# A change to a kernel

A Trainium2 kernel in Tile for eight cores. Each change is traced through the code before it is run; then its result is given, and at the end why.

## The inputs

From the reference program:

~~~python
kernel_name = 'mk_hybrid_d1_jaxref_r4_1ec242'
~~~

The reference program's inputs, by name, type and shape, before any split over the cores:

~~~text
L0_attn_a_x: bfloat16 [16, 512, 256]
L0_attn_a_w_qkv: bfloat16 [256, 768]
L0_attn_a_b_qkv: bfloat16 [768]
L0_attn_a_w_out: bfloat16 [256, 256]
L0_attn_a_b_out: bfloat16 [256]
L0_attn_b_Wq: bfloat16 [256, 512]
L0_attn_b_bq: bfloat16 [512]
L0_attn_b_Wk: bfloat16 [256, 512]
L0_attn_b_bk: bfloat16 [512]
L0_attn_b_Wv: bfloat16 [256, 512]
L0_attn_b_bv: bfloat16 [512]
L0_attn_b_Wg: bfloat16 [256, 512]
L0_attn_b_bg: bfloat16 [512]
L0_attn_b_Wo: bfloat16 [512, 256]
L0_attn_b_bo: bfloat16 [256]
L0_ffn_Wg: bfloat16 [16, 256]
L0_ffn_bias_corr: bfloat16 [16]
L0_ffn_W1: bfloat16 [16, 128, 256]
L0_ffn_W2: bfloat16 [16, 256, 128]
L0_ffn_Ws1: bfloat16 [256, 256]
L0_ffn_Ws2: bfloat16 [256, 256]
~~~

## The kernel

This version passes the check below.

~~~python
import concourse.bass as bass
import concourse.tile as tile
from concourse import mybir
BF = mybir.dt.bfloat16
F32 = mybir.dt.float32
ACTF = mybir.ActivationFunctionType
ALU = mybir.AluOpType
AX = mybir.AxisListType
NB = 2
S = 512
T = 4
D = 256
NH = 16
E = 16
EPS = 1e-5
CWE = 4
LAG = 4
GB = (((0, 0, 256), (1, 128, 128)), ((0, 256, 256), (1, 256, 256), (2, 256, 256), (3, 384, 128)))
LB = (((0, 192, 0), (1, 192, 192)), ((2, 192, 128), (3, 128, 0)))
LO = (0, 256, 640, 512)
PTG = 3 * 7168
BAT = (PTG, 32768)
CWO = 36864
def columns(blocks):
    at, c = {}, 0
    for j, q, n in blocks:
        at[j] = c
        c += n
    return at, c
def input_shard_spec():
    return {"L0_attn_a_x": (("core_a", "core_b", "hbm"), None, None)}
class K:
    def nt(self, pool):
        n = "mm" if pool is self.mm else "acc" if pool is self.accp else "fh"
        return dict(name=n + "ps", tag=n)
def setup(tc, k, ins):
    nc = tc.nc
    c = k.const
    k.xin = c.tile([128, NB, T, D], BF, name="xin")
    wqkv = c.tile([128, 2, 768], BF, name="wqkv")
    xv = ins["L0_attn_a_x"].rearrange("b (t p) d -> b p t d", p=128)
    nc.sync.dma_start(out=k.xin[:, 0], in_=xv[0])
    nc.scalar.dma_start(out=wqkv[:], in_=ins["L0_attn_a_w_qkv"].rearrange("(k p) n -> p k n", p=128))
    nc.sync.dma_start(out=k.xin[:, 1], in_=xv[1])
    k.ident = c.tile([128, 128], BF, name="ident")
    nc.gpsimd.memset(k.ident[:], 0.0)
    nc.gpsimd.affine_select(
        out=k.ident[:], in_=k.ident[:], compare_op=ALU.not_equal, fill=1.0,
        base=0, pattern=[[-1, 128]], channel_multiplier=1,
    )
    k.mhalf = c.tile([128, T], F32, name="mhalf")
    nc.gpsimd.memset(k.mhalf[:], -0.5)
    k.band = c.tile([128, 192], BF, name="band")
    nc.gpsimd.memset(k.band[:], 1.0)
    nc.gpsimd.affine_select(
        out=k.band[:], in_=k.band[:], compare_op=ALU.is_ge, fill=0.0, base=0,
        pattern=[[1, 192]], channel_multiplier=-1,
    )
    nc.gpsimd.affine_select(
        out=k.band[:], in_=k.band[:], compare_op=ALU.is_ge, fill=0.0, base=64,
        pattern=[[-1, 192]], channel_multiplier=1,
    )
    k.band2 = c.tile([128, 320], BF, name="band2")
    nc.vector.tensor_copy(out=k.band2[:, 0:128], in_=k.band[:, 0:128])
    nc.vector.tensor_copy(out=k.band2[:, 128:320], in_=k.band[:])
    bqkv = ins["L0_attn_a_b_qkv"]
    qkb = c.tile([128, 8], BF, name="qkb")
    nc.vector.memset(qkb[:], 0.0)
    src = bqkv[0:512].rearrange("(qk t g d) -> g d (qk t)", qk=2, t=4, g=4)
    with nc.allow_non_contiguous_dma("small bias"):
        for g in range(4):
            for r in range(2):
                nc.sync.dma_start(out=qkb[32 * g + 16 * r:32 * g + 16 * r + 16, :], in_=src[g])
    k.qkb = c.tile([128, 8], F32, name="qkbf")
    nc.vector.tensor_scalar(out=k.qkb[:, 0:4], in0=qkb[:, 0:4], scalar1=0.125, scalar2=None, op0=ALU.mult)
    nc.vector.tensor_copy(out=k.qkb[:, 4:8], in_=qkb[:, 4:8])
    k.wq = c.tile([128, 2, 512], BF, name="wqpad")
    k.wk = c.tile([128, 2, 512], BF, name="wkpad")
    for kk in range(2):
        for dst, o, sc in ((k.wk, 256, 1.0), (k.wq, 0, 0.125)):
            nc.scalar.activation(
                out=dst[:, kk].rearrange("p (h r d) -> p h r d", r=2, d=16),
                in_=wqkv[:, kk, o:o + 256].rearrange("p (h d) -> p h d", d=16).unsqueeze(2).to_broadcast([128, NH, 2, 16]),
                func=ACTF.Copy, scale=sc,
            )
    k.wv = wqkv
    k.va = [c.tile([128, T, NH, 17], BF, name=f"va{b}") for b in range(NB)]
    for b in range(NB):
        nc.vector.memset(k.va[b][:].rearrange("p t h d -> p (t h) d")[:, :, 16:17], 1.0)
    k.pt = [k.ov.tile([128, 4, 896], BF, name=f"ptl{n}", offset=n * 7168) for n in range(3)]
    for p in k.pt:
        for j in range(3):
            nc.vector.memset(p[:, :, LO[j] + 192:LO[j] + 256], 0.0)
def setup2(tc, k, ins):
    nc = tc.nc
    c = k.const
    bqkv = ins["L0_attn_a_b_qkv"]
    k.lt = c.tile([128, 4, 4], F32, name="ltm")
    nc.gpsimd.memset(k.lt[:], 1.0)
    nc.gpsimd.affine_select(
        out=k.lt[:], in_=k.lt[:], compare_op=ALU.is_gt, fill=0.0, base=0,
        pattern=[[1, 4], [-1, 4]], channel_multiplier=0,
    )
    k.wout = c.tile([128, 2, D], BF, name="wout")
    nc.sync.dma_start(out=k.wout[:], in_=ins["L0_attn_a_w_out"].rearrange("(k p) n -> p k n", p=128))
    boutb = c.tile([128, D], BF, name="boutb")
    nc.sync.dma_start(out=boutb[:], in_=ins["L0_attn_a_b_out"].partition_broadcast(128))
    bvc = c.tile([128, 2], BF, name="bvc")
    with nc.allow_non_contiguous_dma("small bias"):
        nc.sync.dma_start(out=bvc[:], in_=bqkv[512:768].rearrange("(k p) -> p k", p=128))
    bvb = c.tile([128, 2, 128], BF, name="bvb")
    nc.vector.tensor_copy(out=bvb[:], in_=bvc[:].unsqueeze(2).to_broadcast([128, 2, 128]))
    ps = k.fh.tile([128, 512], F32, name="fhps", tag="fh")
    for kk in range(2):
        nc.tensor.matmul(ps[:, 0:D], lhsT=bvb[:, kk, :], rhs=k.wout[:, kk, :], start=kk == 0, stop=kk == 1)
    k.b1 = c.tile([128, D], F32, name="b1")
    nc.vector.tensor_tensor(out=k.b1[:], in0=ps[:, 0:D], in1=boutb[:], op=ALU.add)
    k.res = [k.resp.tile([128, T, D], F32, name=f"resA{b}", tag="x", bufs=5) for b in range(NB)]
    for b in range(NB):
        nc.gpsimd.tensor_tensor(
            out=k.res[b][:], in0=k.xin[:, b],
            in1=k.b1[:].unsqueeze(1).to_broadcast([128, T, D]), op=ALU.add,
        )
    yield
def setup_ffn(tc, k, ins):
    nc = tc.nc
    c = k.const
    w1n = k.ov.tile([128, 18, D], BF, name="w1n", offset=CWO)
    nc.sync.dma_start(out=w1n[:, 0:16, :], in_=ins["L0_ffn_W1"].rearrange("e i h -> i e h"))
    nc.sync.dma_start(out=w1n[:, 16:18, :], in_=ins["L0_ffn_Ws1"].rearrange("(e i) h -> i e h", e=2))
    w2n = k.ov.tile([128, 18, 2, 128], BF, name="w2n", offset=CWO + 9216)
    for m in range(2):
        nc.sync.dma_start(
            out=w2n[:, 0:16, m, :],
            in_=ins["L0_ffn_W2"].rearrange("e (m p) i -> m p e i", p=128)[m],
        )
    for m in range(2):
        nc.sync.dma_start(
            out=w2n[:, 16:18, m, :],
            in_=ins["L0_ffn_Ws2"].rearrange("(m p) (e i) -> m p e i", p=128, e=2)[m],
        )
    wgn = k.stage.tile([16, D], BF, name="wgn")
    nc.sync.dma_start(out=wgn[:], in_=ins["L0_ffn_Wg"])
    ecb = c.tile([128, E], BF, name="ecb")
    nc.sync.dma_start(out=ecb[:], in_=ins["L0_ffn_bias_corr"].partition_broadcast(128))
    k.ecb = c.tile([128, E], F32, name="ecbf")
    nc.vector.tensor_copy(out=k.ecb[:], in_=ecb[:])
    k.wg = c.tile([128, 2, E], BF, name="wgT")
    ps = k.fh.tile([128, 1024], BF, name="fhps", tag="fh")
    for kk in range(2):
        nc.tensor.transpose(ps[:, kk * 16:(kk + 1) * 16], wgn[:, kk * 128:(kk + 1) * 128], k.ident[0:16, 0:16])
    nc.vector.tensor_copy(out=k.wg[:].rearrange("p k e -> p (k e)"), in_=ps[:, 0:32])
    k.w1 = c.tile([128, 18, 2, 128], BF, name="w1T")
    k.w2 = c.tile([128, 18, 2, 128], BF, name="w2T")
    n = 0
    order = [4, 0, 1, 2, 3]
    for g in order:
        e0, ne = g * 4, (4 if g < 4 else 2)
        for dst, src in ((k.w1, w1n), (k.w2, w2n)):
            ps = k.fh.tile([128, 8, 128], BF, name="fhps", tag="fh")
            for e in range(ne):
                for kk in range(2):
                    s = src[:, e0 + e, kk * 128:(kk + 1) * 128] if src is w1n else src[:, e0 + e, kk, :]
                    nc.tensor.transpose(ps[:, e * 2 + kk, :], s, k.ident[:])
            o = dst[:, e0:e0 + ne].rearrange("p e k i -> p (e k) i")
            if n % 2 == 0:
                nc.scalar.copy(out=o, in_=ps[:, 0:2 * ne])
            else:
                nc.vector.tensor_copy(out=o, in_=ps[:, 0:2 * ne])
            n += 1
            yield
def setup_b(tc, k, ins):
    nc = tc.nc
    c = k.const
    wn = {}
    for nm in ("Wq", "Wk", "Wv", "Wg"):
        pool = k.stage if nm in ("Wq", "Wk") else c
        wn[nm] = pool.tile([128, 2, 512], BF, name="b" + nm)
        nc.sync.dma_start(out=wn[nm][:], in_=ins["L0_attn_b_" + nm].rearrange("(k p) n -> p k n", p=128))
    k.bwv, k.bwg = wn["Wv"], wn["Wg"]
    k.bwo = c.tile([128, 4, D], BF, name="bWo")
    nc.sync.dma_start(out=k.bwo[:], in_=ins["L0_attn_b_Wo"].rearrange("(k p) n -> p k n", p=128))
    cols = k.stage.tile([128, 3, 4], BF, name="bcols")
    with nc.allow_non_contiguous_dma("small bias"):
        for n, nm in enumerate(("bq", "bk", "bg")):
            nc.sync.dma_start(out=cols[:, n, :], in_=ins["L0_attn_b_" + nm].rearrange("(d p) -> p d", p=128))
    k.bg = c.tile([128, 4], F32, name="bbg")
    nc.vector.tensor_scalar(out=k.bg[:], in0=cols[:, 2, :], scalar1=0.5, scalar2=None, op0=ALU.mult)
    k.bv = c.tile([128, 512], BF, name="bbv")
    nc.gpsimd.memset(k.bv[:], 0.0)
    nc.sync.dma_start(out=k.bv[0:1, :], in_=ins["L0_attn_b_bv"].rearrange("(o n) -> o n", o=1))
    bo = c.tile([128, D], BF, name="bbo")
    nc.sync.dma_start(out=bo[:], in_=ins["L0_attn_b_bo"].partition_broadcast(128))
    k.bo = bo
    wT = {}
    for nm in ("Wq", "Wk"):
        wT[nm] = k.stage.tile([128, 4, 2, 128], BF, name="T" + nm)
        ps = k.fh.tile([128, 8, 128], BF, name="fhps", tag="fh")
        for d in range(4):
            for kk in range(2):
                nc.tensor.transpose(ps[:, d * 2 + kk, :], wn[nm][:, kk, d * 128:(d + 1) * 128], k.ident[:])
        nc.scalar.copy(out=wT[nm][:].rearrange("p d k i -> p (d k) i"), in_=ps[:])
        yield
    k.M = c.tile([128, 2, D], BF, name="bM")
    for m in range(2):
        ps = k.fh.tile([128, 512], F32, name="fhps", tag="fh")
        for d in range(4):
            nc.tensor.matmul(
                ps[:, 0:D], lhsT=wT["Wq"][:, d, m, :], rhs=wT["Wk"][:, d].rearrange("p k i -> p (k i)"),
                start=d == 0, stop=d == 3,
            )
        nc.vector.tensor_copy(out=k.M[:, m, :], in_=ps[:, 0:D])
        yield
    k.u = c.tile([128, 2], F32, name="bu")
    k.w = c.tile([128, 2, 128], BF, name="bw")
    k.c0 = c.tile([128, 1], F32, name="bc0")
    bqb = k.stage.tile([128, 4, 128], BF, name="bqb")
    nc.vector.tensor_copy(out=bqb[:], in_=cols[:, 0, :].unsqueeze(2).to_broadcast([128, 4, 128]))
    for dst, nm, bcol in ((k.u, "Wk", 0), (k.w, "Wq", 1)):
        for m in range(2):
            ps = k.fh.tile([128, 512], F32, name="fhps", tag="fh")
            for d in range(4):
                nc.tensor.matmul(ps[:, 0:1], lhsT=wT[nm][:, d, m, :], rhs=cols[:, bcol, d:d + 1], start=d == 0, stop=d == 3)
            if nm == "Wk":
                nc.vector.tensor_copy(out=dst[:, m:m + 1], in_=ps[:, 0:1])
            else:
                nc.vector.tensor_copy(out=dst[:, m, :], in_=ps[:, 0:1].to_broadcast([128, 128]))
    ps = k.fh.tile([128, 512], F32, name="fhps", tag="fh")
    for d in range(4):
        nc.tensor.matmul(ps[:, 0:1], lhsT=bqb[:, d, :], rhs=cols[:, 1, d:d + 1], start=d == 0, stop=d == 3)
    nc.vector.tensor_copy(out=k.c0[:], in_=ps[:, 0:1])
    k.ones = c.tile([128, 128], BF, name="ones")
    nc.gpsimd.memset(k.ones[:], 1.0)
    k.row0 = c.tile([128, 128], BF, name="row0")
    nc.gpsimd.memset(k.row0[:], 0.0)
    nc.gpsimd.memset(k.row0[0:1, :], 1.0)
    k.cmask = c.tile([128, 128], BF, name="cmask")
    nc.gpsimd.memset(k.cmask[:], 0.0)
    nc.gpsimd.affine_select(
        out=k.cmask[:], in_=k.cmask[:], compare_op=ALU.is_ge, fill=-1e30, base=0,
        pattern=[[-1, 128]], channel_multiplier=1,
    )
def layernorm(tc, k, src, h, hT, dve=False, pool=None):
    nc = tc.nc
    pool = pool or k.mm
    nt = src.shape[1]
    st = k.small.tile([128, nt, 6], F32, name="lnst")
    mv = k.small.tile([128, nt, 2], F32, name="lnmv")
    for t in range(nt):
        nc.vector.bn_stats(out=st[:, t, :], in_=src[:, t, :])
        nc.vector.bn_aggr(out=mv[:, t, :], in_=st[:, t, :])
    ve = k.small.tile([128, nt], F32, name="lnve")
    nc.gpsimd.tensor_scalar(out=ve[:], in0=mv[:, :, 1], scalar1=EPS, scalar2=None, op0=ALU.add)
    rs = k.small.tile([128, nt], F32, name="lnrs")
    nc.gpsimd.tensor_tensor(out=rs[:], in0=ve[:], in1=k.mhalf[:, 0:nt], op=ALU.pow)
    ps = pool.tile([128, 2, nt * 128], BF, **k.nt(pool))
    for t in range(nt):
        nc.vector.tensor_scalar(
            out=h[:, t, :], in0=src[:, t, :], scalar1=mv[:, t, 0:1], scalar2=rs[:, t:t + 1],
            op0=ALU.subtract, op1=ALU.mult,
        )
        for kk in range(2):
            nc.tensor.transpose(ps[:, kk, t * 128:(t + 1) * 128], h[:, t, kk * 128:(kk + 1) * 128], k.ident[:])
    (nc.vector.tensor_copy if dve else nc.scalar.copy)(out=hT, in_=ps[:])
def attn_a_qkv(tc, k, b):
    nc = tc.nc
    early = k.accp if b else k.mm
    h = k.act.tile([128, T, D], BF, name="h")
    hT = k.act.tile([128, 2, 512], BF, name="hT")
    layernorm(tc, k, k.xin[:, b], h, hT[:], dve=b > 0, pool=early)
    yield
    qT = k.act.tile([128, 4, 512], BF, name="qT", tag="a4b")
    kT = k.act.tile([128, 4, 512], BF, name="kT", tag="a4a")
    va = k.va[b]
    for hg in range(4):
        for dst, w, n in ((kT, k.wk, 4), (qT, k.wq, 0)):
            ps = early.tile([128, 512], F32, **k.nt(early))
            for kk in range(2):
                nc.tensor.matmul(
                    ps[:], lhsT=w[:, kk, hg * 128:(hg + 1) * 128], rhs=hT[:, kk, :], start=kk == 0, stop=kk == 1
                )
            bias = k.qkb[:, n + hg:n + hg + 1]
            if n:
                nc.vector.tensor_scalar(out=dst[:, hg, :], in0=ps[:], scalar1=bias, scalar2=None, op0=ALU.add)
            else:
                nc.scalar.activation(out=dst[:, hg, :], in_=ps[:], func=ACTF.Identity, bias=bias)
        yield
        if hg == 0:
            for t2 in range(2):
                ps = early.tile([128, 2, D], F32, **k.nt(early))
                for t in range(2):
                    for kk in range(2):
                        tt = t2 * 2 + t
                        nc.tensor.matmul(
                            ps[:, t, :], lhsT=hT[:, kk, tt * 128:(tt + 1) * 128], rhs=k.wv[:, kk, 512:768],
                            start=kk == 0, stop=kk == 1,
                        )
                nc.vector.tensor_copy(
                    out=va[:, 2 * t2:2 * t2 + 2, :, 0:16], in_=ps[:].rearrange("p t (h d) -> p t h d", d=16)
                )
            yield
    return qT, kT
def attn_a(tc, k, b, hf, qk, x1):
    nc = tc.nc
    qT, kT = qk.out
    va = k.va[b]
    cx = k.act.tile([128, 2, D], BF, name="cx")
    pt = {}
    def scores(hg):
        if hg:
            banks = (LB[hf],)
            dst = k.pt[hg - 1]
        else:
            at, w = columns(GB[hf])
            banks = [[(j, n, at[j]) for j, q, n in GB[hf]]]
            if w > 512:
                banks = [banks[0][0:2], banks[0][2:]]
            dst = k.ov.tile([128, 4, w], BF, name="ptg", tag="ptg", bufs=2, offset=PTG)
        pt[hg] = dst
        for bank in banks:
            c0 = min(o for _, _, o in bank)
            w = sum(n for _, n, _ in bank)
            for hp in range(2):
                ps2 = [k.mm.tile([128, 512], F32, name="mmps", tag="mm") for _ in range(2)]
                for j, n, o in bank:
                    q = max(j * 128, hf * 256) if hg == 0 else j * 128
                    for hh in range(2):
                        g = hp * 2 + hh
                        r = slice(32 * g, 32 * g + 32)
                        nc.tensor.matmul(
                            ps2[hh][:, o - c0:o - c0 + n], lhsT=kT[r, hg, j * 128:(j + 1) * 128],
                            rhs=qT[r, hg, q:q + n], start=True, stop=True,
                            tile_position=(32 * g, 0),
                        )
                for hh in range(2):
                    g, ps = hp * 2 + hh, ps2[hh]
                    if hg == 0:
                        nc.scalar.activation(out=dst[:, g, c0:c0 + w], in_=ps[:, 0:w], func=ACTF.Exp)
                    elif hf == 0:
                        nc.scalar.activation(
                            out=dst[:, g, 0:512].rearrange("p (j n) -> p j n", j=2)[:, :, 0:192],
                            in_=ps[:, 0:384].rearrange("p (j n) -> p j n", j=2), func=ACTF.Exp,
                        )
                    else:
                        nc.scalar.activation(out=dst[:, g, 512:832], in_=ps[:, 0:320], func=ACTF.Exp)
                yield
        if hg == 0:
            for j in (2 * hf, 2 * hf + 1):
                v = dst[:, :, at[j]:at[j] + 128]
                nc.gpsimd.affine_select(
                    out=v, in_=v, compare_op=ALU.is_ge, fill=0.0, base=0,
                    pattern=[[0, 4], [1, 128]], channel_multiplier=-1,
                )
        elif hf == 0:
            for g2 in range(2):
                v = dst[:, 2 * g2:2 * g2 + 2, 0:512].rearrange("p h (j n) -> p h j n", j=2)[:, :, :, 0:192]
                nc.vector.tensor_tensor(
                    out=v, in0=v, in1=k.band[:].unsqueeze(1).unsqueeze(1).to_broadcast([128, 2, 2, 192]), op=ALU.mult
                )
        else:
            eng = nc.gpsimd if hg == 2 else nc.vector
            v = dst[:, :, 512:832]
            eng.tensor_tensor(
                out=v, in0=v, in1=k.band2[:].unsqueeze(1).to_broadcast([128, 4, 320]), op=ALU.mult
            )
    def values(hgs):
        ps = k.mm.tile([128, 512], F32, name="mmps", tag="mm")
        for n, hg in enumerate(hgs):
            for i2 in range(2):
                i = 2 * hf + i2
                for g in range(4):
                    if hg:
                        cols = [(i, LO[i])] + ([(i - 1, LO[i - 1] + 128)] if i else [])
                    else:
                        at, _ = columns(GB[hf])
                        cols = [(j, at[j] + i * 128 - max(j * 128, hf * 256)) for j in range(i + 1)]
                    c0 = ((n * 4 + g) * 2 + i2) * 17
                    for m, (j, o) in enumerate(cols):
                        nc.tensor.matmul(
                            ps[:, c0:c0 + 17], lhsT=pt[hg][:, g, o:o + 128], rhs=va[:, j, 4 * hg + g, :],
                            start=m == 0, stop=m == len(cols) - 1,
                        )
        nh = 4 * len(hgs)
        pv = ps[:, 0:nh * 34].rearrange("p (h i d) -> p h i d", i=2, d=17)
        rl = k.small.tile([128, nh, 2, 1], F32, name="rl")
        nc.vector.reciprocal(out=rl[:], in_=pv[:, :, :, 16:17])
        h0 = 4 * hgs[0]
        nc.vector.tensor_tensor(
            out=cx[:, :, h0 * 16:(h0 + nh) * 16].rearrange("p i (h d) -> p h i d", d=16),
            in0=pv[:, :, :, 0:16], in1=rl[:].to_broadcast([128, nh, 2, 16]), op=ALU.mult,
        )
    yield from scores(0)
    yield from scores(1)
    yield from scores(2)
    values((0, 1))
    yield
    yield from scores(3)
    values((2, 3))
    yield
    cps = k.mm.tile([128, 2, 256], BF, name="mmps", tag="mm")
    for i in range(2):
        for kk in range(2):
            nc.tensor.transpose(cps[:, kk, i * 128:(i + 1) * 128], cx[:, i, kk * 128:(kk + 1) * 128], k.ident[:])
    cT = k.act.tile([128, 2, 256], BF, name="cT")
    nc.scalar.copy(out=cT[:], in_=cps[:])
    ps = k.mm.tile([128, 2, D], F32, name="mmps", tag="mm")
    for t in range(2):
        for kk in range(2):
            nc.tensor.matmul(
                ps[:, t, :], lhsT=cT[:, kk, t * 128:(t + 1) * 128], rhs=k.wout[:, kk, :],
                start=kk == 0, stop=kk == 1,
            )
    sl = slice(2 * hf, 2 * hf + 2)
    nc.vector.tensor_tensor(out=x1[:, sl, :], in0=ps[:], in1=k.res[b][:, sl, :], op=ALU.add)
def router(tc, k, hT, T, pool):
    nc = tc.nc
    v = nc.vector
    sm = k.small
    ps = pool.tile([128, 512], F32, **k.nt(pool))
    for t in range(T):
        for kk in range(2):
            nc.tensor.matmul(
                ps[:, t * E:(t + 1) * E], lhsT=hT[:, kk, t * 128:(t + 1) * 128], rhs=k.wg[:, kk, :],
                start=kk == 0, stop=kk == 1,
            )
    s = sm.tile([128, T, E], F32, name="rs")
    nc.scalar.activation(out=s[:].rearrange("p t e -> p (t e)"), in_=ps[:, 0:T * E], func=ACTF.Exp, scale=-1.0)
    v.tensor_scalar(out=s[:], in0=s[:], scalar1=1.0, scalar2=None, op0=ALU.add)
    v.reciprocal(out=s[:], in_=s[:])
    c = sm.tile([128, T, E], F32, name="rc")
    v.tensor_tensor(out=c[:], in0=s[:], in1=k.ecb[:].unsqueeze(1).to_broadcast([128, T, E]), op=ALU.add)
    c4 = c[:].rearrange("p t (g x) -> p (t g) x", x=4)
    pr = sm.tile([128, T * 4, 6], F32, name="rpr")
    v.tensor_tensor(out=pr[:, :, 0:3], in0=c4[:, :, 0:3], in1=c4[:, :, 1:4], op=ALU.add)
    v.tensor_tensor(out=pr[:, :, 3:5], in0=c4[:, :, 0:2], in1=c4[:, :, 2:4], op=ALU.add)
    v.tensor_tensor(out=pr[:, :, 5:6], in0=c4[:, :, 0:1], in1=c4[:, :, 3:4], op=ALU.add)
    gs = sm.tile([128, T, 4], F32, name="rgs")
    v.tensor_reduce(out=gs[:].rearrange("p t g -> p (t g)"), in_=pr[:], axis=AX.X, op=ALU.max)
    ga = gs[:].unsqueeze(3).to_broadcast([128, T, 4, 4])
    gb = gs[:].unsqueeze(2).to_broadcast([128, T, 4, 4])
    ls = sm.tile([128, T, 4, 8], F32, name="rls")
    v.tensor_tensor(out=ls[:, :, :, 4:8], in0=gb, in1=ga, op=ALU.is_equal)
    v.tensor_tensor(out=ls[:, :, :, 0:4], in0=gb, in1=ga, op=ALU.is_gt)
    v.tensor_tensor(out=ls[:, :, :, 4:8], in0=ls[:, :, :, 4:8], in1=k.lt[:].unsqueeze(1).to_broadcast([128, T, 4, 4]), op=ALU.mult)
    gm = sm.tile([128, T * 4], F32, name="rgm")
    v.tensor_reduce(out=gm[:], in_=ls[:].rearrange("p t a b -> p (t a) b"), axis=AX.X, op=ALU.add)
    arr = sm.tile([128, T, 20], F32, name="rarr")
    v.memset(arr[:, :, 16:20], -3e38)
    v.scalar_tensor_tensor(
        out=arr[:, :, 0:16].rearrange("p t (g x) -> p t g x", x=4),
        in0=gm[:].rearrange("p (t g) -> p t g", g=4).unsqueeze(3).to_broadcast([128, T, 4, 4]), scalar=1.5,
        in1=c[:].rearrange("p t (g x) -> p t g x", x=4), op0=ALU.is_lt, op1=ALU.mult,
    )
    m8 = sm.tile([128, T, 8], F32, name="rm8")
    for t in range(T):
        v.max(out=m8[:, t, :], in_=arr[:, t, 0:16])
    v.memset(m8[:, :, 4:8], -3e38)
    rp = sm.tile([128, T, 20], F32, name="rrp")
    for t in range(T):
        v.match_replace(out=rp[:, t, :], in_to_replace=m8[:, t, :], in_values=arr[:, t, :], imm_value=1e30)
    w = sm.tile([128, T, E], F32, name="rw")
    sw = sm.tile([128, T], F32, name="rsw")
    for t in range(T):
        v.scalar_tensor_tensor(
            out=w[:, t, :], in0=rp[:, t, 0:16], scalar=1e29, in1=s[:, t, :], op0=ALU.is_ge, op1=ALU.mult,
            accum_out=sw[:, t:t + 1],
        )
    v.tensor_scalar(out=sw[:], in0=sw[:], scalar1=1e-20, scalar2=0.4, op0=ALU.add, op1=ALU.mult)
    v.reciprocal(out=sw[:], in_=sw[:])
    cw = sm.tile([128, T, E], BF, name="rcw")
    v.tensor_tensor(out=cw[:], in0=w[:], in1=sw[:].unsqueeze(2).to_broadcast([128, T, E]), op=ALU.mult)
    for t in range(T):
        nc.tensor.matmul(ps[0:E, t * 128:(t + 1) * 128], lhsT=cw[:, t, :], rhs=k.ident[:], start=True, stop=True)
    cwT = sm.tile([16, T * 128], BF, name="rcwT")
    v.tensor_copy(out=cwT[:], in_=ps[0:E, 0:T * 128])
    dr = k.dram.tile([16, T * 128], BF, name="cwd")
    nc.sync.dma_start(out=dr[:], in_=cwT[:])
    ne = CWE * 4 // T
    out = []
    for q in range(E // ne):
        cwb = k.ov.tile([128, ne, T * 128], BF, name="cwb", tag="cwb", bufs=6, offset=CWO)
        nc.sync.dma_start(
            out=cwb[:].rearrange("p e t -> p (e t)"),
            in_=dr[ne * q:ne * (q + 1), :].rearrange("e t -> (e t)").partition_broadcast(128),
        )
        out.append(cwb)
    return out
def ffn_pre(tc, k, x, tiles, pool=None):
    t0, nt = tiles
    with tc.high_priority():
        h = k.act.tile([128, nt, D], BF, name="hf")
        hT = k.act.tile([128, 2, nt * 128], BF, name="hTf", bufs=3)
        layernorm(tc, k, x[:, t0:t0 + nt, :], h, hT[:], pool=pool)
        cwb = router(tc, k, hT, nt, pool or k.mm)
    ne = CWE * 4 // nt
    def half(n):
        q0 = n * 256
        def weights(ep):
            q, e0 = divmod(2 * ep, ne)
            return cwb[q][:, e0:e0 + 2, q0:q0 + 256]
        return hT[:, :, q0:q0 + 256], weights
    return [half(n) for n in range(nt // 2)]
def ffn(tc, k, x, hf, pre, y=None, sink=None, last=False):
    nc = tc.nc
    hT, weights = pre
    order = [8] + list(range(8))
    acc = k.accp.tile([128, 2, D], F32, name="accps", tag="acc")
    hid = {}
    def up(n):
        ep = order[n]
        r = hid[n] = k.hid.tile([128, 2, 256], BF, name="hr")
        ps = k.fh.tile([128, 2, 256], F32, name="fhps", tag="fh")
        for e in range(2):
            for kk in range(2):
                nc.tensor.matmul(
                    ps[:, e], lhsT=k.w1[:, ep * 2 + e, kk, :], rhs=hT[:, kk], start=kk == 0, stop=kk == 1
                )
        nc.scalar.activation(out=r[:], in_=ps[:], func=ACTF.Relu)
        if n % 4 == 3:
            nc.scalar.activation(out=r[:], in_=r[:], func=ACTF.Square)
        else:
            eng = nc.gpsimd if n % 3 == 2 else nc.vector
            eng.tensor_tensor(out=r[:], in0=r[:], in1=r[:], op=ALU.mult)
    def down(n, ts=(0, 1)):
        ep, r = order[n], hid[n]
        if ep != 8 and 0 in ts:
            nc.vector.tensor_tensor(out=r[:], in0=r[:], in1=weights(ep), op=ALU.mult)
        for t in ts:
            for e in range(2):
                nc.tensor.matmul(
                    acc[:, t, :], lhsT=r[:, e, t * 128:(t + 1) * 128],
                    rhs=k.w2[:, ep * 2 + e].rearrange("p m h -> p (m h)"),
                    start=(n == 0 and e == 0 and t == 0), stop=(n == 8 and e == 1),
                    skip_group_check=True,
                )
    if last:
        for n in range(9 + LAG):
            if n < 9:
                up(n)
            if n >= LAG:
                down(n - LAG, (0,))
            yield
        for t in range(2):
            if t:
                for n in range(9):
                    down(n, (1,))
            yh = k.resp.tile([128, D], BF, name="yt", tag="xo", bufs=4)
            nc.vector.tensor_tensor(out=yh[:], in0=acc[:, t, :], in1=x[:, 2 * hf + t, :], op=ALU.add)
            sink(t, yh)
        return
    for n in range(9 + LAG):
        if n < 9:
            up(n)
        if n >= LAG:
            down(n - LAG)
        yield
    sl = slice(2 * hf, 2 * hf + 2)
    if sink is None:
        nc.vector.tensor_tensor(out=y[:, sl, :], in0=acc[:], in1=x[:, sl, :], op=ALU.add)
    else:
        yh = k.resp.tile([128, 2, D], BF, name="yh", tag="xo", bufs=4)
        nc.vector.tensor_tensor(out=yh[:], in0=acc[:], in1=x[:, sl, :], op=ALU.add)
        sink(yh)
class StateB:
    def __init__(self, k, b, x):
        self.x = x
        self.h = k.act.tile([128, T, D], BF, name="bh", tag="h")
        self.hT = k.act.tile([128, 2, 512], BF, name="bhT", tag="hT")
        self.qp = k.act.tile([128, 2, 512], BF, name="qp", tag="a4a")
        self.rT = k.act.tile([128, 512], BF, name="brT")
        self.at = k.ov.tile([128, 4, 512], BF, name=f"bat{b}", offset=BAT[b])
        self.xb = k.resp.tile([128, T, D], F32, name="xb", tag="x", bufs=5)
        self.x3 = k.resp.tile([128, T, D], F32, name="x3", tag="x", bufs=5)
def attn_b(tc, k, s, hf):
    nc = tc.nc
    t0, c0 = 2 * hf, 256 * hf
    cs = slice(c0, c0 + 256)
    ts_ = slice(t0, t0 + 2)
    layernorm(tc, k, s.x[:, ts_, :], s.h[:, ts_, :], s.hT[:, :, cs])
    hT, qp, at = s.hT, s.qp, s.at
    yield
    nc.gpsimd.tensor_tensor(
        out=s.xb[:, ts_, :], in0=s.x[:, ts_, :], in1=k.bo[:].unsqueeze(1).to_broadcast([128, 2, D]), op=ALU.add)
    ps = k.mm.tile([128, 2, 256], F32, name="mmps", tag="mm")
    for m in range(2):
        for kk in range(2):
            nc.tensor.matmul(ps[:, m], lhsT=k.M[:, kk, m * 128:(m + 1) * 128], rhs=hT[:, kk, cs], start=kk == 0, stop=kk == 1)
    for m in range(2):
        nc.scalar.activation(out=qp[:, m, cs], in_=ps[:, m], func=ACTF.Identity, bias=k.u[:, m:m + 1])
    ps = k.mm.tile([128, 512], F32, name="mmps", tag="mm")
    for kk in range(2):
        nc.tensor.matmul(ps[:, 0:256], lhsT=k.w[:, kk, :], rhs=hT[:, kk, cs], start=kk == 0, stop=kk == 1)
    nc.vector.tensor_scalar(out=s.rT[:, cs], in0=ps[:, 0:256], scalar1=k.c0[:], scalar2=None, op0=ALU.add)
    yield
    ps = k.mm.tile([128, 2, 128], F32, name="mmps", tag="mm")
    nc.tensor.matmul(ps[:], lhsT=k.ident[:], rhs=k.cmask[:].unsqueeze(1).to_broadcast([128, 2, 128]),
                     start=True, stop=False, skip_group_check=True)
    for i in range(2):
        sl = slice(c0 + i * 128, c0 + (i + 1) * 128)
        for kk in range(2):
            nc.tensor.matmul(ps[:, i, :], lhsT=qp[:, kk, sl], rhs=hT[:, kk, sl], start=False, stop=kk == 1, skip_group_check=True)
    nm = k.small.tile([128, 2], F32, name="bnm")
    nc.vector.tensor_reduce(out=nm[:], in_=ps[:], axis=AX.X, op=ALU.max)
    sc = 512 ** -0.5
    nc.vector.tensor_scalar(out=nm[:], in0=nm[:], scalar1=-sc, scalar2=None, op0=ALU.mult)
    pe = k.act.tile([128, 2, 128], BF, name="bpe")
    sm = k.small.tile([128, 2], F32, name="bsm")
    for i in range(2):
        nc.scalar.activation(out=pe[:, i, :], in_=ps[:, i, :], func=ACTF.Exp, bias=nm[:, i:i + 1], scale=sc, accum_out=sm[:, i:i + 1])
    nc.vector.reciprocal(out=sm[:], in_=sm[:])
    nc.vector.tensor_tensor(out=pe[:], in0=pe[:], in1=sm[:].unsqueeze(2).to_broadcast([128, 2, 128]), op=ALU.mult)
    for bank in (((0, 128, 128),),) if hf == 0 else (((0, 256, 256), (1, 256, 256)), ((2, 384, 128),)):
        ps = k.mm.tile([128, 512], F32, name="mmps", tag="mm")
        o = 0
        for j, q, n in bank:
            for kk in range(2):
                nc.tensor.matmul(ps[:, o:o + n], lhsT=hT[:, kk, j * 128:(j + 1) * 128], rhs=qp[:, kk, q:q + n],
                                 start=kk == 0, stop=False)
            nc.tensor.matmul(ps[:, o:o + n], lhsT=k.row0[:], rhs=s.rT[:, q:q + n], start=False, stop=True)
            o += n
        j, q, n = bank[0]
        nc.vector.tensor_copy(
            out=at[:, j:j + len(bank), q:q + n], in_=ps[:, 0:o].rearrange("p (j n) -> p j n", j=len(bank)))
    yield
    pt = k.mm.tile([128, 2, 128], BF, name="mmps", tag="mm")
    for i in range(2):
        nc.tensor.transpose(pt[:, i, :], pe[:, i, :], k.ident[:])
    for i in range(2):
        nc.vector.tensor_copy(out=at[:, t0 + i, c0 + i * 128:c0 + (i + 1) * 128], in_=pt[:, i, :])
    yield
    parts = [(j, max(c0, j * 128) - c0) for j in range(t0 + 2)]
    ps = k.mm.tile([128, 2, 256], F32, name="mmps", tag="mm")
    for m in range(2):
        for j, o in parts:
            nc.tensor.matmul(ps[:, m, o:256], lhsT=s.h[:, j, m * 128:(m + 1) * 128], rhs=at[:, j, c0 + o:c0 + 256],
                             start=j == 0 and m == 0, stop=j == t0 + 1, skip_group_check=True)
    g = k.act.tile([128, 2, 256], BF, name="bgT")
    nc.scalar.mul(out=g[:], in_=ps[:], mul=0.5)
    ps = k.mm.tile([128, 512], F32, name="mmps", tag="mm")
    for j, o in parts:
        nc.tensor.matmul(ps[:, o:256], lhsT=k.ones[:], rhs=at[:, j, c0 + o:c0 + 256],
                         start=j == 0, stop=j == t0 + 1, skip_group_check=True)
    rsum = k.act.tile([128, 256], BF, name="brs")
    nc.scalar.mul(out=rsum[:], in_=ps[:, 0:256], mul=0.5)
    yield
    th = k.act.tile([128, 4, 256], BF, name="bth", tag="a4b")
    oT = k.act.tile([128, 4, 256], BF, name="boT", tag="a4b")
    for d2 in range(2):
        ps = k.mm.tile([128, 2, 256], F32, name="mmps", tag="mm")
        for d in range(2):
            ds = slice((2 * d2 + d) * 128, (2 * d2 + d + 1) * 128)
            for kk in range(2):
                nc.tensor.matmul(ps[:, d], lhsT=k.bwg[:, kk, ds], rhs=hT[:, kk, cs], start=kk == 0, stop=kk == 1)
        for d in range(2):
            dd = 2 * d2 + d
            nc.scalar.activation(out=th[:, dd, :], in_=ps[:, d], func=ACTF.Tanh, bias=k.bg[:, dd:dd + 1], scale=0.5)
        ps = k.mm.tile([128, 2, 256], F32, name="mmps", tag="mm")
        for d in range(2):
            ds = slice((2 * d2 + d) * 128, (2 * d2 + d + 1) * 128)
            for kk in range(2):
                nc.tensor.matmul(ps[:, d], lhsT=k.bwv[:, kk, ds], rhs=g[:, kk, :], start=kk == 0, stop=False)
            nc.tensor.matmul(ps[:, d], lhsT=k.bv[:, ds], rhs=rsum[:], start=False, stop=True)
        nc.vector.scalar_tensor_tensor(
            out=oT[:, 2 * d2:2 * d2 + 2, :], in0=th[:, 2 * d2:2 * d2 + 2, :], scalar=1.0, in1=ps[:], op0=ALU.add, op1=ALU.mult)
        yield
    ps = k.mm.tile([128, 2, D], F32, name="mmps", tag="mm")
    for t in range(2):
        for d in range(4):
            nc.tensor.matmul(ps[:, t, :], lhsT=oT[:, d, t * 128:(t + 1) * 128], rhs=k.bwo[:, d, :], start=d == 0, stop=d == 3)
    nc.vector.tensor_tensor(out=s.x3[:, ts_, :], in0=ps[:], in1=s.xb[:, ts_, :], op=ALU.add)
def send(k, cc, n, y):
    every = k.every[n]
    inc = cc.remote_dma_broadcast_einops(
        every[:], y, remote_sem=cc.sems[n], repeat="R p f -> S p R f"
    )
    cc.wait_inc(cc.sems[n], inc, acquire=[every[:]])
def store(tc, k, n, engines):
    nc = tc.nc
    unit = min(n, 3)
    tiles = (0, 1) if n < 3 else (n - 3,)
    o = k.out.rearrange("(r b) (h t p) d -> b h t p r d", b=2, h=2, p=128)[unit // 2, unit % 2]
    m = 0
    for i, t in enumerate(tiles):
        for rh in range(2):
            engines[m % len(engines)].dma_start(
                out=o[t, :, 4 * rh:4 * rh + 4, :],
                in_=k.every[n][:, 4 * rh:4 * rh + 4, i * D:(i + 1) * D],
            )
            m += 1
class Job:
    def __init__(self, gen, steps):
        self.gen, self.steps, self.n, self.done, self.out = gen, steps, 0, False, None
    def step(self, n=1):
        for _ in range(n):
            if self.done:
                return
            try:
                next(self.gen)
                self.n += 1
            except StopIteration as e:
                self.done, self.out = True, e.value
    def finish(self):
        while not self.done:
            self.step()
        return self.out
def weave(*jobs, until=lambda: False):
    while not until() and not all(j.done for j in jobs):
        min((j for j in jobs if not j.done), key=lambda j: j.n / j.steps).step()
def kernel(tc, ins, outs):
    nc = tc.nc
    ins = {n: t[tuple(slice(None) for _ in t.shape)] for n, t in ins.items()}
    out = outs[0][tuple(slice(None) for _ in outs[0].shape)]
    k = K()
    from contextlib import ExitStack
    with ExitStack() as es:
        P = lambda **a: es.enter_context(tc.tile_pool(**a))
        k.const = P(name="const", bufs=1)
        k.ov = P(name="ov", bufs=1)
        k.stage = P(name="stage", bufs=1)
        k.act = P(name="act", bufs=2)
        k.small = P(name="small", bufs=2)
        k.resp = P(name="resp", bufs=2)
        k.hid = P(name="hid", bufs=11)
        k.dram = P(name="dramp", bufs=2, space=bass.MemoryType.DRAM)
        k.mm = P(name="mm", bufs=4, space=bass.MemoryType.PSUM)
        k.fh = P(name="fh", bufs=2, space=bass.MemoryType.PSUM)
        k.accp = P(name="accp", bufs=2, space=bass.MemoryType.PSUM)
        def run(gen):
            return Job(gen, 1).finish()
        setup(tc, k, ins)
        a0 = Job(attn_a_qkv(tc, k, 0), 6)
        a0.step(2)
        run(setup2(tc, k, ins))
        a0.finish()
        x1 = [k.resp.tile([128, T, D], F32, name=f"x1{b}", tag="x", bufs=5) for b in range(NB)]
        x2 = [None, None]
        sf = Job(setup_ffn(tc, k, ins), 10)
        a1 = Job(attn_a_qkv(tc, k, 1), 6)
        sb = Job(setup_b(tc, k, ins), 4)
        at = [[Job(attn_a(tc, k, b, hf, q, x1[b]), 10) for hf in range(2)] for b, q in enumerate((a0, a1))]
        weave(at[0][0], sf, a1, until=lambda: at[0][0].n == 9)
        at[0][1].step(4)
        at[0][0].finish()
        pre = ffn_pre(tc, k, x1[0], (0, 2), k.fh)
        weave(at[0][1], sf, a1, sb, until=lambda: at[0][1].n == 11)
        weave(sf, a1)
        at[1][0].step(2)
        at[0][1].finish()
        pre += ffn_pre(tc, k, x1[0], (2, 2), k.fh)
        sb.finish()
        at[1][0].step(7)
        at[1][1].step(4)
        at[1][0].finish()
        at[1][1].finish()
        x2[0] = k.resp.tile([128, T, D], F32, name="x20", tag="x", bufs=5)
        for hf in range(2):
            run(ffn(tc, k, x1[0], hf, pre[hf], y=x2[0]))
        pre = ffn_pre(tc, k, x1[1], (0, 4))
        s0 = StateB(k, 0, x2[0])
        for hf in range(2):
            run(attn_b(tc, k, s0, hf))
        x2[1] = k.resp.tile([128, T, D], F32, name="x21", tag="x", bufs=5)
        for hf in range(2):
            run(ffn(tc, k, x1[1], hf, pre[hf], y=x2[1]))
        pre0 = ffn_pre(tc, k, s0.x3, (0, 4))
        k.out = out
        k.every = [
            k.ov.tile([128, 8, w * D], BF, name=f"every{n}", offset=o)
            for n, (w, o) in enumerate(((2, 0), (2, 8192), (2, 16384), (1, 24576), (1, 28672)))
        ]
        flat = lambda y: y[:].rearrange("p t d -> p (t d)")
        s1 = StateB(k, 1, x2[1])
        with tc.collective(replica_groups=[list(range(8))], shared_outs=[e[:] for e in k.every], sems=5) as cc:
            run(attn_b(tc, k, s1, 0))
            pre1 = ffn_pre(tc, k, s1.x3, (0, 2))
            g = Job(ffn(tc, k, s0.x3, 0, pre0[0], sink=lambda y: send(k, cc, 0, flat(y))), 14)
            b1 = Job(attn_b(tc, k, s1, 1), 7)
            weave(b1, g, until=lambda: b1.done)
            pre1 += ffn_pre(tc, k, s1.x3, (2, 2))
            g.finish()
            run(ffn(tc, k, s0.x3, 1, pre0[1], sink=lambda y: send(k, cc, 1, flat(y))))
            run(ffn(tc, k, s1.x3, 0, pre1[0], sink=lambda y: send(k, cc, 2, flat(y))))
            for n in range(3):
                store(tc, k, n, [nc.sync])
            run(ffn(tc, k, s1.x3, 1, pre1[1], last=True, sink=lambda t, y: send(k, cc, 3 + t, y[:])))
        store(tc, k, 3, [nc.sync, nc.scalar])
        store(tc, k, 4, [nc.sync, nc.scalar])
~~~

## The check

Each version is built for the chip and then run in the instruction-level simulator with its race detector on. The run must end, and the outputs must be finite and agree with the reference within bounds. A version can fail by a data race, a semaphore race, a deadlock, NaN or inf, wrong values, a read of memory that it has not written, or a refusal by the build. The simulator fills memory that was never written with NaN and refuses most reads of bytes that still belong to an earlier tile. Tile gives a tile its slot at its first write; tiles of one tag take their slots in the order in which the code first writes them, while other ready work may be reordered; a deadlock over slots is found when the kernel is built. The race detector takes semaphore waits and drains, with what follows from them, as order. Queue order serves between TensorE's matmuls and transposes, except in the row-tile case below; on another engine it does not order a compute instruction's write after an earlier compute instruction's read, whatever the distance. It also counts as data races, when nothing orders them, two engines on one PSUM bank and 32-partition quadrant, reads included; two matmuls from different row tiles of one tiling mode into one bank and quadrant; and two Pool instructions in which different Q7 cores both read or both write the same 16 partitions, the cores being counted from each operand's start partition. A wait on an engine's compute instruction covers its earlier compute instructions. Most reads of SBUF or PSUM bytes last written under another tensor's name are refused, padding included.

## Change 1, to the kernel above

~~~diff
--- before.py
+++ after.py
@@ -1,6 +1,7 @@
 import concourse.bass as bass
 import concourse.tile as tile
 from concourse import mybir
+from concourse.libnrt import PhysicalAddress, get_dma_mask_from_physical, logical_to_physical_core_id
 BF = mybir.dt.bfloat16
 F32 = mybir.dt.float32
 ACTF = mybir.ActivationFunctionType
@@ -668,12 +669,21 @@
         for d in range(4):
             nc.tensor.matmul(ps[:, t, :], lhsT=oT[:, d, t * 128:(t + 1) * 128], rhs=k.bwo[:, d, :], start=d == 0, stop=d == 3)
     nc.vector.tensor_tensor(out=s.x3[:, ts_, :], in0=ps[:], in1=s.xb[:, ts_, :], op=ALU.add)
-def send(k, cc, n, y):
-    every = k.every[n]
-    inc = cc.remote_dma_broadcast_einops(
-        every[:], y, remote_sem=cc.sems[n], repeat="R p f -> S p R f"
-    )
-    cc.wait_inc(cc.sems[n], inc, acquire=[every[:]])
+def send(tc, k, cc, n, y):
+    for arm in tc.SwitchCoreId([mybir.EngineType.Pool], n=128):
+        rank = arm.logical % 8
+        phys = logical_to_physical_core_id(arm.logical - rank, arm.node_id_4)
+        to = PhysicalAddress.from_phys(phys, node_id=arm.node_id_4)
+        cc.remote_dma(
+            k.every[n][:, rank, :], y, remote_sem=cc.sems[n], pid=to.pnc, routing_id=to.rid,
+            dma_engine_mask=get_dma_mask_from_physical(arm.pa.phys, phys),
+        )
+        if rank == 0:
+            inc = sum(
+                get_dma_mask_from_physical(logical_to_physical_core_id(arm.logical + r, arm.node_id_4), phys).bit_count()
+                for r in range(8)
+            )
+            cc.wait_inc(cc.sems[n], inc, acquire=[k.every[n][:]])
 def store(tc, k, n, engines):
     nc = tc.nc
     unit = min(n, 3)
@@ -773,15 +783,15 @@
         with tc.collective(replica_groups=[list(range(8))], shared_outs=[e[:] for e in k.every], sems=5) as cc:
             run(attn_b(tc, k, s1, 0))
             pre1 = ffn_pre(tc, k, s1.x3, (0, 2))
-            g = Job(ffn(tc, k, s0.x3, 0, pre0[0], sink=lambda y: send(k, cc, 0, flat(y))), 14)
+            g = Job(ffn(tc, k, s0.x3, 0, pre0[0], sink=lambda y: send(tc, k, cc, 0, flat(y))), 14)
             b1 = Job(attn_b(tc, k, s1, 1), 7)
             weave(b1, g, until=lambda: b1.done)
             pre1 += ffn_pre(tc, k, s1.x3, (2, 2))
             g.finish()
-            run(ffn(tc, k, s0.x3, 1, pre0[1], sink=lambda y: send(k, cc, 1, flat(y))))
-            run(ffn(tc, k, s1.x3, 0, pre1[0], sink=lambda y: send(k, cc, 2, flat(y))))
+            run(ffn(tc, k, s0.x3, 1, pre0[1], sink=lambda y: send(tc, k, cc, 1, flat(y))))
+            run(ffn(tc, k, s1.x3, 0, pre1[0], sink=lambda y: send(tc, k, cc, 2, flat(y))))
             for n in range(3):
                 store(tc, k, n, [nc.sync])
-            run(ffn(tc, k, s1.x3, 1, pre1[1], last=True, sink=lambda t, y: send(k, cc, 3 + t, y[:])))
+            run(ffn(tc, k, s1.x3, 1, pre1[1], last=True, sink=lambda t, y: send(tc, k, cc, 3 + t, y[:])))
         store(tc, k, 3, [nc.sync, nc.scalar])
         store(tc, k, 4, [nc.sync, nc.scalar])
~~~

### Trace

1. The diff, hunk by hunk.
 - Import: adds `PhysicalAddress`, `get_dma_mask_from_physical` and `logical_to_physical_core_id`.
 - `send`: the one `remote_dma_broadcast_einops` into `every[:]` becomes a `SwitchCoreId` on Pool with 128 arms. Each arm has one `cc.remote_dma` into `k.every[n][:, rank, :]`, and `cc.wait_inc` stands only in arms with `rank == 0`. It touches `cc.sems[0..4]` and the five `every` tiles.
 - Call sites: `tc` is passed at all four sinks. `store` and its five calls are unchanged.

2. Who sent what to whom before. `repeat="R p f -> S p R f"` let every sender's `y` reach every receiver in that sender's slot. Each core's `every[n]`, shape [128, 8, w*256] with w = 2, 2, 2, 1, 1, was filled by eight writes. The wait on `cc.sems[n]` ran on every core and acquired `every[:]`.

3. Destination now, run by hand. The target is `logical_to_physical_core_id(arm.logical - rank, arm.node_id_4)`.
 - Arm logical 0: rank 0, target logical 0, slot `every[n][:, 0, :]`.
 - Arm logical 3: rank 3, target logical 3 - 3 = 0, slot 3.
 - Arm logical 7: rank 7, target logical 0, slot 7.
 - Arm logical 13: rank 5, target logical 8, slot 5.

 No loop over receivers exists in the arm; `for r in range(8)` occurs only inside the `sum` for `inc`. So each core sends once, to the group's first core. The all-to-all exchange has become a gather onto rank 0.

4. Is the gather itself well formed on rank 0? Sources: `flat(y)` is [128, 512] for sends 0 to 2, and `y[:]` is [128, 256] for sends 3 and 4. The slot `every[n][:, rank, :]` is [128, 512] or [128, 256]. The shapes agree, and eight disjoint slots cover the tile.

5. Does the semaphore count on rank 0 agree? The wait sums, over r = 0..7, the bit counts of `get_dma_mask_from_physical(source r, phys)`. In a rank-0 arm `phys` is the core itself, and sender r uses the mask from `arm.pa.phys` to that same `phys`. If `arm.pa.phys` is the physical id of that arm's logical core, as the names say, the same eight masks stand on both sides. That each engine in the mask posts one increment is not settled by the printed lines; the Trainium skill's account of DMA completion, with each participating engine posting its own +1, is consistent with a sum of engines. Five sends use five distinct semaphores, so increments of different sends cannot fill one another's count.

6. Could two sends collide on rank 0's bytes? `every` offsets are 0, 8192, 16384, 24576 and 28672. The sizes are 8*512*2 = 8192 bytes three times and 8*256*2 = 4096 twice, ending at 32768. They are disjoint, and the layout is unchanged from before.

7. Lifetime of the source. `yh` is a `k.resp` tile with tag "xo" and `bufs=4`; five are used over the kernel (three `yh`, two `yt`). The fifth must take the slot of an earlier one, likely the first, so its first write waits for that one's send to finish its read. That edge belongs to Tile and the collective through `cc.remote_dma`, whose body is not printed. Nothing on the page gives a fault here.

8. Now ranks 1 to 7: who writes their `every[n]`? On core 3 the executed arm holds only the `remote_dma`, whose destination is core 0. No arm of any core names logical 3 as a target. No local instruction writes `every`: its uses in the printed code are `send`, `store`, the allocation and `shared_outs`. So on cores 1 to 7 all five tiles receive nothing.

9. Do those cores still read them? `store` has no condition on rank. `for n in range(3): store(tc, k, n, [nc.sync])` runs on every core, and so do `store(tc, k, 3, ...)` and `store(tc, k, 4, ...)`. Each DMA reads `k.every[n][:, 4 * rh:4 * rh + 4, i * D:(i + 1) * D]`. For n = 0, t = 0, rh = 0 that is slots 0 to 3, columns 0 to 255, from `k.ov` offset 0 onward. On core 3 even its own slot is empty, since its block went to core 0.

10. What lies in those bytes on core 3? `k.ov` offset 0 first belonged to `ptl0` (0 to 7168), then `ptl1` (7168 to 14336) and `ptl2` (to 21504), followed by `ptg` slots from 21504 and `bat0` at 21504 to 25600. The first store therefore reads bytes last written under `ptl0`: attention probabilities and the zero pads from `nc.vector.memset(p[:, :, LO[j] + 192:LO[j] + 256], 0.0)`. The check refuses most reads of bytes last written under another tensor's name. Were it allowed, stale probabilities would go to `out`, giving wrong values on seven cores.

11. Could the missing wait on cores 1 to 7 hang something instead? Their arms wait for nothing, so they run ahead. Rank 0 waits for eight arrivals, which all eight cores do send. No cycle appears. The missing wait also leaves no order between the stores and any arrival there, but no arrival exists, so no race arises from it.

12. Could the build stop first? `arm.node_id_4`, `arm.pa`, a wait inside an arm and the three imported names depend on lines not printed. `SwitchCoreId` is issued on Pool and the operands are SBUF slices, so no PSUM operand is involved. No printed line shows a refusal.

13. Weighing. The certain fault is step 9: on seven of eight cores the stores read `every` tiles that nothing ever fills, on any schedule. Wrong values would be the later form of the same fault, and a build refusal stays an unseen risk. A pass would need only rank 0 to be simulated or judged, which the stated eight-core check does not suggest. The forecast is a refused read in the first `store` on a core other than rank 0.

Verdict before the run: it reads memory that it has not written, or goes out of bounds (chance of passing: 13 in 100).

### Result

The version read memory that it had not written, or went out of bounds.

~~~text
concourse.bass_interp.WorkerFailure: Worker process crashed during simulation: 2 (exit code 1), 3 (exit code 1), 4 (exit code 1), 6 (exit code 1), 7 (exit code 1)
Worker 2 raised RuntimeError: Attempt to read data for sbuf tensor every0_2271 (id: 249) accessed memory that's potentially conflicting with
- ptl0_168 (line 91, id: 18)
(The other workers' errors are in this exception's `raised`, and on stderr.)
~~~

## Trying a fix

Steps 8 to 10 found this. Worker 2 runs an arm with rank 1, so nothing fills its `every0_2271`; the read, likely in the first `store`, meets bytes of `ptl0_168`. Each arm has to send to all eight cores, and every rank has to declare its own wait.

~~~diff
--- before.py
+++ after.py
@@ -673,16 +673,13 @@
     for arm in tc.SwitchCoreId([mybir.EngineType.Pool], n=128):
         rank = arm.logical % 8
-        phys = logical_to_physical_core_id(arm.logical - rank, arm.node_id_4)
-        to = PhysicalAddress.from_phys(phys, node_id=arm.node_id_4)
-        cc.remote_dma(
-            k.every[n][:, rank, :], y, remote_sem=cc.sems[n], pid=to.pnc, routing_id=to.rid,
-            dma_engine_mask=get_dma_mask_from_physical(arm.pa.phys, phys),
-        )
-        if rank == 0:
-            inc = sum(
-                get_dma_mask_from_physical(logical_to_physical_core_id(arm.logical + r, arm.node_id_4), phys).bit_count()
-                for r in range(8)
+        cores = [logical_to_physical_core_id(arm.logical - rank + r, arm.node_id_4) for r in range(8)]
+        for phys in cores:
+            to = PhysicalAddress.from_phys(phys, node_id=arm.node_id_4)
+            cc.remote_dma(
+                k.every[n][:, rank, :], y, remote_sem=cc.sems[n], pid=to.pnc, routing_id=to.rid,
+                dma_engine_mask=get_dma_mask_from_physical(arm.pa.phys, phys),
             )
-            cc.wait_inc(cc.sems[n], inc, acquire=[k.every[n][:]])
+        inc = sum(get_dma_mask_from_physical(c, cores[rank]).bit_count() for c in cores)
+        cc.wait_inc(cc.sems[n], inc, acquire=[k.every[n][:]])
 def store(tc, k, n, engines):
     nc = tc.nc
~~~

Every core now receives eight disjoint slots in each of the five tiles, and its stores wait for the summed count of the eight masks aimed at it. Space is unchanged. The risk is the count: masks between cores other than rank 0 may have other sizes, and how many increments one send posts is not printed. Eight sends per arm in 128 arms also enlarge the program. The sums follow each mask, so a pass is more likely than not. Chance of passing: 74 in 100.

The patched version passed the check.

The run confirms that sends to all eight cores and a count declared in every arm end the refused read in the simulator; the patched version was not run on a chip. The patch cures the fault and keeps the explicit masked sends, giving up one send per arm. "its stores wait for the summed count of the eight masks aimed at it" is not exact: after the join they wait for the largest total over the arms, the rest being padded up.

## Why change 1 failed

The check's stated rule decides: most reads of bytes last written under another tensor's name are refused, and a receive buffer that no local instruction writes is written only on a core that some send reaches.

The earlier kernel has the same stores; its `repeat="R p f -> S p R f"` push filled all eight slots on every core. On a chip the failing stores would copy stale attention bytes into those cores' `out` (not run); whether anyone uses those copies is not printed.

The trace in hindsight. Steps 3, 8, 9 and 10 decided it.

Step 2's "The wait on `cc.sems[n]` ran on every core" is false: `wait_inc` executes nothing; the later reads of `every[:]` wait. Step 11's "Their arms wait for nothing, so they run ahead" is false in its contrast: no arm is held by `wait_inc`, rank 0's included. After the join the stores on every core depend on the largest announced count, padded up on cores 1 to 7, so the wait it calls missing is there. Its conclusion of no hang stands.

Steps 5, 7 and 12 left unseen lines open. The patched version keeps the three imports, the switch on Pool, `cc.remote_dma` and a wait inside an arm, so the build accepts them. Its mask sums and the five-tile "xo" reuse raise nothing in the simulator.

To carry over. When an all-to-all push becomes per-rank sends, list every destination core for each arm; then check that each core which still reads the receive buffer is a destination of the sender of every slot that it reads, since a padded semaphore count does not show that data arrived.
